# A change to a kernel

A Trainium2 kernel in Tile. Each change is traced through the code before it is run; then its result is given, and at the end why.

## The inputs

From the reference program:

~~~python
kernel_name = 'mk_gnn_ffn_d1_gnn_r16_c94e8f'
~~~

The reference program's inputs, by name, type and shape:

~~~text
x: float32 [3125, 768]
src: int32 [50000]
dst: int32 [50000]
L0_gnn_W1: float32 [768, 768]
L0_gnn_a_src1: float32 [8, 96]
L0_gnn_a_dst1: float32 [8, 96]
L0_gnn_b1: float32 [768]
L0_gnn_W2: float32 [768, 768]
L0_gnn_a_src2: float32 [1, 768]
L0_gnn_a_dst2: float32 [1, 768]
L0_gnn_b2: float32 [768]
L0_ffn_router_w: float32 [8, 768]
L0_ffn_probe_w: float32 [24, 768]
L0_ffn_router_emb: float32 [8, 24]
L0_ffn_fatigue: float32 [8]
L0_ffn_energy: float32 [8]
L0_ffn_w_fast1: float32 [8, 768, 192]
L0_ffn_w_slow1: float32 [8, 768, 192]
L0_ffn_h_fast1: float32 [8, 768, 192]
L0_ffn_m_gate1: float32 [8]
L0_ffn_b1: float32 [8, 192]
L0_ffn_w_fast2: float32 [8, 192, 768]
L0_ffn_w_slow2: float32 [8, 192, 768]
L0_ffn_h_fast2: float32 [8, 192, 768]
L0_ffn_m_gate2: float32 [8]
L0_ffn_b2: float32 [8, 768]
~~~

## The kernel

This version passes the check below. Parts that the changes do not touch are left out, as marked.

~~~python
import math
from contextlib import ExitStack
import numpy as np
import concourse.bass as bass
import concourse.tile as tile
from concourse import mybir
F32 = mybir.dt.float32
F16 = mybir.dt.float16
BF = mybir.dt.bfloat16
I32 = mybir.dt.int32
AF = mybir.ActivationFunctionType
OP = mybir.AluOpType
AX = mybir.AxisListType
PSUM = bass.MemoryType.PSUM
DRAM = bass.MemoryType.DRAM
N = 3125
C = 768
E = 50000
NT = 25
NP = NT * 128
NB = 49
ET = 9
EC = 391
EP = 51456
LO = [0, 0, 8, 16, 24, 32, 40, 40, 40]
WIN = 24
RW = 16 + 2 * C
GW = RW + 32
H1 = 8
# ... lines 30 to 37 stand in the diff
def constants():
    p = np.arange(128)
    c16 = np.zeros((128, 128 + 64 + ET * WIN + 128 + 128 + MT), np.float16)
    c16[:, :128] = np.eye(128)
    c16[:, 128:192] = np.arange(64)
    o = 192 + ET * WIN
    c16[:, 192:o] = (np.array(LO)[:, None] + np.arange(WIN)).reshape(-1)
    c16[:, o:o + 128] = p[:, None] < p[None, :]
    c16[:, o + 128:o + 256] = p
    c16[:, o + 256:] = np.arange(MT)
    c32 = np.zeros((128, 128 + 126 + 126 + 8 + 2 + MT + NT), np.float32)
    c32[:, :128] = np.eye(128)
    j = np.arange(126)
    c32[:, 128:254] = 64 * (j // ET)
    c32[:, 254:380] = np.array(LO)[j % ET]
    c32[:, 380:388] = np.arange(8)
    c32[:, 388] = 128 - p
    c32[:, 389] = p < N - 128 * (NT - 1)
    c32[:, 390:390 + MT] = np.arange(MT)
    c32[:, 390 + MT:] = 31 - np.arange(NT)
    return {"c16": c16, "c32": c32}
class K:
    pass
def build(tc, a, upto=99):
    nc = tc.nc
    V, A, T, G, SY = nc.vector, nc.scalar, nc.tensor, nc.gpsimd, nc.sync
    es = ExitStack()
    with es:
        per = es.enter_context(tc.tile_pool(name="per", bufs=1))
        dram = es.enter_context(tc.tile_pool(name="dram", bufs=1, space=DRAM))
        pstack = es.enter_context(ExitStack())
        gnn = pstack.enter_context(tc.tile_pool(name="gnn", bufs=1, side="right"))
        def dtile(name, shape, dt):
            if name in a:
                return a[name]
            return dram.tile(shape, dt, name=name)
        tab1 = dtile("tab1", [NP, RW // 2], I32)
        tab2 = dtile("tab2", [NP, RW // 2], I32)
        c16 = per.tile([128, 448 + ET * WIN + MT], F16)
        SY.dma_start(c16, a["c16"])
        c32 = per.tile([128, 390 + MT + NT], F32)
        SY.dma_start(c32, a["c32"])
        idh = c16[:, 0:128]
        iota64 = c16[:, 128:192]
        iwin = c16[:, 192:192 + ET * WIN].rearrange("p (t d) -> p t d", t=ET)
        o = 192 + ET * WIN
        tril = c16[:, o:o + 128]
        iota128 = c16[:, o + 128:o + 256]
        iota56h = c16[:, o + 256:]
        idf = c32[:, 0:128]
        iota8 = c32[:, 380:388]
        iota56 = c32[:, 390:390 + MT]
        NFL = 256
        flg = per.tile([128, 2, NFL], F32)
        V.memset(flg, 0.0)
        nflag = [0, 0]
        def flag(kind=0):
            nflag[kind] += 1
            return flg[:, kind, nflag[kind] - 1:nflag[kind]]
        idx = gnn.tile([128, NB * ET], I32)
        drel = gnn.tile([128, NB * ET], F16)
        alall = gnn.tile([128, NT, 16], F32)
        aldm = gnn.tile([128, NB, 2, 2, 16], F16)
        V.memset(aldm, 0.0)
        ones = per.tile([128, 128], F16)
        V.memset(ones, 1.0)
        w2h = gnn.tile([128, 6, C], F16)
        w2l = gnn.tile([128, 6, C], F16)
        v2 = gnn.tile([96, 8, 4], F16)
        rwh = gnn.tile([128, 6, 2, RR], F16)
        w1d = dram.tile([8, 128, W1W], F16, name="w1d")
        w2d = dram.tile([8, 97, W2W], F16, name="w2d")
        tab3 = dtile("tab3", [NP, C], I32)
        rt = per.tile([128, NT, RR], F32)
        rf = per.tile([128, 6, RR], F32)
        b1c = gnn.tile([96, H1], F32)
        SY.dma_start(b1c, a["b1"].rearrange("(h p) -> p h", h=H1))
        lnb = gnn.tile([128, 1], F32)
        V.memset(lnb, 14 * math.log(2.0))
        def rsqrt(out, var, t, scale, eps=1e-5):
# ... lines 118 to 211 left out
        with ExitStack() as p1:
# ... lines 213 to 263 left out
            def prep_w1(k):
# ... lines 265 to 267 left out
                for j in range(2):
                    tm = sb.tile([128, C], F32, name="tm")
                    (V, G)[j].tensor_tensor(tm, w1r[k], avec[:, j], op=OP.mult)
# ... lines 271 to 281 left out
            cnt = one.tile([128, NB + 1], F32)
            cnth = one.tile([128, NB + 1], F16)
            cjunk = one.tile([128, EC], F16)
            stf = one.tile([128, NB + 1], F32)
            sti = one.tile([128, NB + 1], I32)
# ... lines 287 to 291 left out
            def starts():
                V.tensor_copy(cnth, cnt)
                ps = pp.tile([128, NB + 1], F32, name="misc")
# ... lines 295 to 297 left out
                d = one.tile([128, NB], F32)
                V.tensor_tensor(d, stf[:, 1:], stf[:, :NB], op=OP.subtract)
# ... lines 300 to 353 left out
            def moe1(e):
# ... lines 355 to 357 left out
                G.tensor_tensor(r[0], r[0], r[2], op=OP.add)
# ... lines 359 to 363 left out
                SY.dma_start(w1d[e][:, 0:W1W - 192], o.rearrange("p k l c -> p (k l c)"))
            def moe2(e):
# ... lines 366 to 370 left out
                G.tensor_tensor(r[0][0:96], r[0][0:96], r[2][0:96], op=OP.add)
# ... lines 372 to 376 left out
                SY.dma_start(w2d[e], o.rearrange("p k l c -> p (k l c)"))
            def moe_bias():
# ... lines 379 to 385 left out
                G.memset(br, 0.0)
# ... lines 387 to 389 left out
                SY.dma_start(w1d.rearrange("e p c -> p e c")[:, :, W1W - 192:], br)
# ... lines 391 to 443 left out
            for i in range(NT):
# ... lines 445 to 453 left out
                if i < 7:
                    counts(7 * i, min(7 * i + 7, NB))
                if i == 7:
                    counts(NB, NB + 1)
# ... lines 458 to 462 left out
                if 10 <= i < 20:
                    for b in range(5 * (i - 10), min(NB, 5 * (i - 9))):
# ... lines 465 to 511 left out
        for j in range(3):
            g = big[:, j * ET * GW:(j + 1) * ET * GW].rearrange("p (t c) -> p t c", t=ET)
            G.memset(g[:, :, RW:], 0.0)
            GB.append(g)
        w2s = big[0:97, 0:8 * W2W].rearrange("p (e c) -> p e c", e=8)
        w1s = big[:, 8 * W2W:].rearrange("p (e c) -> p e c", e=8)
# ... lines 518 to 521 left out
        for j in range(2):
            r = mid.tile([128, 3, 2, H1], BF, name=f"rd{j}")
            V.memset(r, 0.0)
            RD.append(r)
        later = [[] for _ in range(5)]
        def layer(lp, pp, tab, H, aldm, smm, epi, bg=None, last=None):
# ... lines 528 to 531 left out
            def gather(b, t):
                G.indirect_dma_start(out=GB[b % 3][:, t, 0:RW].bitcast(I32), out_offset=None, in_=tab,
                                     in_offset=bass.IndirectOffsetOnAxis(ap=idx[:, ET * b + t:ET * b + t + 1], axis=0))
            def oh(b):
                OH[b] = lp.tile([128, ET + 1, 64], F16, name="oh", bufs=4)
                V.tensor_tensor(OH[b][:, :ET], iota64[:, None, :].to_broadcast([128, ET, 64]),
                                drel[:, ET * b:ET * b + ET, None].to_broadcast([128, ET, 64]), op=OP.is_equal)
                V.memset(OH[b][:, ET], 0.0)
            def tr(b):
                pt = pp.tile([128, 5, 128], F16, name="pt")
                for j in range(5):
                    T.transpose(pt[:, j, :], OH[b][:, 2 * j:2 * j + 2, :], idh)
                OT[b] = lp.tile([128, 5, 128], F16, name="oT", bufs=3)
                A.activation(OT[b], pt, AF.Copy)
            def ex(b):
                EE[b] = pp.tile([128, 512], F32, name="erz", bufs=2)
                e = EE[b][:, 0:10 * NCH].rearrange("p (j q n) -> p j (q n)", j=5, q=2)
                for j in range(5):
                    for hl in range(2):
                        T.matmul(e[:, j, :], OT[b][:, j, :], aldm[:, b, hl].rearrange("p q n -> p (q n)"),
                                 start=(hl == 0), stop=(hl == 1))
            def wt1(b):
                e = EE[b][:, 0:10 * NCH].rearrange("p (t n) -> p t n", n=NCH)[:, 0:ET]
                g = GB[b % 3][:, :, 0:2 * H].bitcast(F32)
                wk = AL[b] = K()
                u = lp.tile([128, ET, H], F32, name="u")
                V.tensor_tensor(u, e[:, :, 0:H], g, op=OP.add)
                V.scalar_tensor_tensor(u, u, 0.2, u, op0=OP.mult, op1=OP.max)
                V.tensor_tensor(u, u, e[:, :, H:], op=OP.subtract)
                wk.w = lp.tile([128, ET, H], F32, name="w")
                A.activation(wk.w, u, AF.Exp, bias=lnb, scale=2.0 ** -6)
                wk.mk = lp.tile([128, ET, WIN], mybir.dt.int16, name="mk")
                V.tensor_tensor(wk.mk, iwin, drel[:, ET * b:ET * b + ET, None].to_broadcast([128, ET, WIN]),
                                op=OP.is_equal)
                V.tensor_scalar(wk.w, wk.w, 2.0 ** 15, None, op0=OP.min)
                wk.h = lp.tile([128, 2, ET, H], F16, name="wh")
                A.activation(wk.h[:, 0], wk.w, AF.Copy)
                V.tensor_scalar(wk.mk, wk.mk, -1.0, None, op0=OP.mult)
                V.tensor_tensor(wk.h[:, 1], wk.w, wk.h[:, 0], op=OP.subtract)
            def zz(b):
                z = EE[b][:, 400:400 + H]
                wk = AL[b]
                for t in range(ET):
                    for hl in range(2):
                        T.matmul(z, OH[b][:, t:t + 2, :].rearrange("p t d -> p (t d)"), wk.h[:, hl, t, :],
                                 start=(t == 0 and hl == 0), stop=(t == ET - 1 and hl == 1))
            def wt2(b):
                z = EE[b][0:64, 400:400 + H]
                zc = lp.tile([64, H], F32, name="zc")
                V.tensor_scalar(zc, z, 1e-30, None, op0=OP.max)
                V.reciprocal(zc, zc)
                rd = RD[b % 2]
                rb = rd[0:64, :, 0, 0:H]
                V.tensor_copy(rb[:, 0], zc)
                V.tensor_tensor(zc, zc, rb[:, 0], op=OP.subtract)
                V.tensor_copy(rb[:, 1], zc)
                V.tensor_tensor(rb[:, 2], zc, rb[:, 1], op=OP.subtract)
                A.activation(rd[64:128, :, 1, 0:H], rb, AF.Copy)
            def rr(b):
                r = EE[b][:, 320:320 + 10 * H].rearrange("p (j q n) -> p j q n", j=5, q=2)
                for j in range(5):
                    for s in range(3):
                        T.matmul(r[:, j], OT[b][:, j, :], RD[b % 2][:, s, :, 0:H], start=(s == 0), stop=(s == 2))
            def wt3(b):
                r = EE[b][:, 320:320 + 10 * H].rearrange("p (t n) -> p t n", n=H)[:, 0:ET]
                wk = AL[b]
                wk.al = lp.tile([128, ET, H], F32, name="al")
                V.scalar_tensor_tensor(wk.al, wk.w, 2.0 ** 14, r, op0=OP.mult, op1=OP.mult)
                wk.ap = lp.tile([128, ET, 2, H, 2], F16, name="ap")
                A.activation(wk.ap[:, :, 0], wk.al[:, :, :, None].to_broadcast([128, ET, H, 2]), AF.Copy)
            def wt4(b):
                wk = AL[b]
                V.tensor_tensor(wk.ap[:, :, 1], wk.al[:, :, :, None].to_broadcast([128, ET, H, 2]), wk.ap[:, :, 0],
                                op=OP.subtract)
                S[b] = lp.tile([128, ET, 2, H, WIN], F16, name="S")
                V.tensor_tensor(
                    S[b].bitcast(I32).rearrange("p t l h d -> p t (l h) d"),
                    wk.mk.bitcast(I32)[:, :, None, :].to_broadcast([128, ET, 2 * H, WIN // 2]),
                    wk.ap.bitcast(I32).rearrange("p t l h d -> p t (l h) d").to_broadcast([128, ET, 2 * H, WIN // 2]),
                    op=OP.bitwise_and)
            with tc.manual_schedule():
                for b in range(3):
                    for t in range(ET):
                        gather(b, t)
# ... lines 616 to 621 stand in the diff
                    if on(1):
                        wt1(it + 1)
                    if it == NB:
                        last()
                    if on(-1):
                        epi(it - 1)
                    if on(0):
                        for t in range(0, 4):
                            smm(it, t, S[it])
                            if on(3):
                                gather(it + 3, t)
                    some(2, 1)
                    if on(1):
                        zz(it + 1)
                    if on(3):
                        oh(it + 3)
                    some(0, 1)
                    some(2, 1)
                    if on(1):
                        wt2(it + 1)
                        rr(it + 1)
                    if on(0):
                        for t in range(4, ET):
                            smm(it, t, S[it])
                            if on(3):
                                gather(it + 3, t)
                    some(1, 1)
                    if on(1):
                        wt3(it + 1)
                        wt4(it + 1)
                    some(1, 4)
                    some(3, 3)
                    if on(2):
                        ex(it + 2)
                    if on(3):
# ... lines 657 to 663 stand in the diff
                    todo = [list(x) for x in later]
                    for x in later:
                        x.clear()
                    def step(n):
                        for f in todo[n]:
                            f()
                        steps[n]()
                    if on(1):
                        wt1(it + 1)
                    step(0)
                    if on(0):
                        for t in range(0, 4):
                            smm(it, t, S[it])
                            if on(3):
                                gather(it + 3, t)
                    if on(1):
                        zz(it + 1)
                    if on(0):
                        for t in range(4, 7):
                            smm(it, t, S[it])
                            if on(3):
                                gather(it + 3, t)
                    if on(3):
                        oh(it + 3)
                    if on(1):
                        wt2(it + 1)
                        rr(it + 1)
                    step(1)
                    if on(1):
                        wt3(it + 1)
                    if on(0):
                        for t in range(7, ET):
                            smm(it, t, S[it])
                            if on(3):
                                gather(it + 3, t)
                    step(2)
                    if on(1):
                        wt4(it + 1)
                    step(3)
                    if on(2):
                        ex(it + 2)
                    if on(3):
                        tr(it + 3)
                    step(4)
        al2 = mid.tile([128, NT, 2], F32)
        with ExitStack() as l1:
            lp = l1.enter_context(tc.tile_pool(name="l1", bufs=2))
            pp = l1.enter_context(tc.tile_pool(name="l1p", bufs=1, space=PSUM))
            Y, VH, VL = {}, {}, {}
            def smm1(b, t, S):
                if t == 0:
                    Y[b] = pp.tile([128, H1, 2, 64], F32, name="Y", bufs=2)
                y, g, lo = Y[b], GB[b % 3], LO[t]
                for h in range(H1):
                    c = 16 + D1 * h
                    T.matmul(y[:, h, :, lo:lo + WIN], g[:, t, c:c + 128], S[:, t, :, h, :],
                             start=(t == 0 and h % 4 == 0), stop=False, skip_group_check=True)
                    T.matmul(y[:, h, 0, lo:lo + WIN], g[:, t, c + C:c + C + 128], S[:, t, 0, h, :],
                             start=False, stop=(t == ET - 1), skip_group_check=True)
            def epi1(b):
                y = Y.pop(b)
                i, par = divmod(b, 2)
                q = K()
                def s0():
                    q.a = lp.tile([96, H1, 64], F32, name="ea")
                    for h in range(H1):
                        A.activation(q.a[:, h], y[0:96, h, 0], AF.Identity, bias=b1c[:, h:h + 1], scale=2.0 ** -20)
                def s1():
                    V.scalar_tensor_tensor(q.a, y[0:96, :, 1], 2.0 ** -20, q.a, op0=OP.mult, op1=OP.add)
                    q.e = lp.tile([96, H1, 64], F32, name="ee")
                    A.activation(q.e, q.a, AF.Exp)
                def s2():
                    V.tensor_scalar(q.a, q.a, 0.0, -1.0, op0=OP.max, op1=OP.add)
                def s3():
                    V.scalar_tensor_tensor(q.a, q.e, 1.0, q.a, op0=OP.min, op1=OP.add)
                    if par == 0:
                        VH[i] = lp.tile([96, H1, 128], F16, name="vh")
                        VL[i] = lp.tile([96, H1, 128], F16, name="vl")
                        if b == NB - 1:
                            V.memset(VH[i], 0.0)
# ... lines 744 to 748 left out
                def s4():
                    if par == 0 and b < NB - 1:
# ... lines 751 to 772 left out
                    later[1].append(lo)
                    later[3].append(fin)
                return [s0, s1, s2, s3, s4]
            layer(lp, pp, tab1, H1, aldm, smm1, epi1)
        def drive(gen, bg):
            def run():
                try:
                    bg[next(gen)].append(run)
# ... lines 781 to 784 left out
        for ph in range(2):
            m = (MA, MT - MA)[ph]
# ... lines 787 to 791 left out
            LS.append(q)
        def lists(one, bank, ph):
            n, m, L = (PA, NT)[ph], (MA, MT - MA)[ph], LS[ph]
# ... lines 795 to 822 left out
            while d < n + 1:
# ... lines 824 to 844 left out
            if ph == 0:
                V.tensor_scalar(rse, ts, -1.0, float(MA), op0=OP.mult, op1=OP.add)
# ... lines 847 to 898 left out
                                slt[:, n0:n0 + w, None].to_broadcast([128, w, m]), op=OP.is_equal)
                V.tensor_tensor(om[:, 0:w], oe[:, 0:w, None, :].to_broadcast([128, w, 4, m]),
                                vx[:, n0:n0 + w, :, None].to_broadcast([128, w, 4, m]), op=OP.mult)
                yield 2
                acc = bank()[:, 0:4 * m]
                for x in range(w):
                    T.matmul(acc, op_[:, x], om[:, x].rearrange("p a b -> p (a b)"), start=(x == 0), stop=(x == w - 1))
                yield 3
                af = ac.rearrange("p a b -> p (a b)")
                if n0 == 0:
                    V.tensor_copy(af, acc)
                else:
                    V.tensor_tensor(af, af, acc, op=OP.add)
            R = NP if ph else 128 * PA
            V.scalar_tensor_tensor(ac[:, 0], ac[:, 0], 128.0, ac[:, 1], op0=OP.mult, op1=OP.add)
            V.tensor_scalar(L.idm, ac[:, 0], -1.0, 4096.0, op0=OP.mult, op1=OP.add)
            V.tensor_scalar(ac[:, 0], ac[:, 0], float(4096 - R + 1), None, op0=OP.max)
            V.tensor_scalar(L.idg, ac[:, 0], -1.0, 4096.0, op0=OP.mult, op1=OP.add)
            V.tensor_tensor(L.gs, ac[:, 2], ac[:, 3], op=OP.add)
            V.tensor_scalar(L.gs, L.gs, 2.0 ** -24, None, op0=OP.mult)
        alm2 = mid.tile([128, NB, 2, 2, 2], F16)
        V.memset(alm2, 0.0)
        with ExitStack() as l2:
            one = l2.enter_context(tc.tile_pool(name="l2c", bufs=1))
            pp = l2.enter_context(tc.tile_pool(name="l2q", bufs=1, space=PSUM))
            mx = one.tile([128, 2], F32)
            M2 = one.tile([128, 2], F32)
            V.tensor_reduce(mx[:, 0:1], al2[:, :, 0], op=OP.max, axis=AX.X)
            V.tensor_reduce(mx[:, 1:2], al2[:, :, 0], op=OP.min, axis=AX.X)
            V.tensor_scalar(mx[:, 1:2], mx[:, 1:2], -1.0, None, op0=OP.mult)
            colmax(one, pp, M2, mx, 2)
            V.tensor_tensor(mx[:, 0:1], M2[:, 0:1], M2[:, 1:2], op=OP.add)
            V.tensor_scalar(flag(1), mx[:, 0:1], 64.0 * 11.0, None, op0=OP.is_gt)
            alm = one.tile([128, NT, 2], F32)
            almh = one.tile([128, 2, NT, 2], F16)
            V.tensor_copy(alm[:, :, 0], al2[:, :, 1])
            V.tensor_scalar(alm[:, :, 1], al2[:, :, 1], M2[:, 0:1], None, op0=OP.add)
            V.scalar_tensor_tensor(alm[:, :, 1], alm[:, :, 1], 0.2, alm[:, :, 1], op0=OP.mult, op1=OP.max)
            V.tensor_copy(almh[:, 0], alm)
            V.scalar_tensor_tensor(almh[:, 1], alm, 1.0, almh[:, 0], op0=OP.mult, op1=OP.subtract, accum_out=flag())
            for hl in range(2):
                for par in range(2):
                    for q in range(2):
                        nb = NT - par
                        (SY, A)[hl].dma_start(alm2[64 * q:64 * q + 64, par::2, hl, q, :],
                                              almh[64 * par:64 * par + 64, hl, 0:nb, :])
        out = a["out"]
        with ExitStack() as l2:
            lp = l2.enter_context(tc.tile_pool(name="l2", bufs=2))
            one = l2.enter_context(tc.tile_pool(name="l2d", bufs=1))
            pp = l2.enter_context(tc.tile_pool(name="l2p", bufs=1, space=PSUM))
            b2b = one.tile([128, C], F32)
            t = a["b2"]
            A.dma_start(b2b, bass.AP(tensor=t.tensor, offset=t.offset, ap=[[0, 128], [1, C]]))
            tn2 = one.tile([128, 3, 5], F32)
            mv2 = one.tile([128, NT, 2], F32)
            rs2 = one.tile([128, NT], F32)
            nm2 = one.tile([128, NT], F32)
            Y, YH, YL, XB = {}, {}, {}, {}
            def smm2(b, t, S):
                if t == 0:
                    Y[b] = pp.tile([128, 6, 64], F32, name="Y", bufs=2)
                y, g, lo = Y[b], GB[b % 3], LO[t]
                for k in range(6):
                    c = 16 + 128 * k
                    for j, (cc, hl) in enumerate(((c, 0), (c, 1), (c + C, 0))):
                        T.matmul(y[:, k, lo:lo + WIN], g[:, t, cc:cc + 128], S[:, t, hl, 0, :],
                                 start=(t == 0 and k == 0 and j == 0), stop=(t == ET - 1 and j == 2),
                                 skip_group_check=True)
            bg = [[], [], [], []]
            LG = 3
            Q = {}
            def pair(i):
                q = Q[i] = K()
                def w2mm(k0):
                    if k0 == 0:
                        q.ps = pp.tile([128, 1024], F32, name="X")
                    for k in range(k0, k0 + 3):
                        for j, (y, w) in enumerate(((YH[i], w2h), (YH[i], w2l), (YL[i], w2h))):
                            for n0, n1 in ((0, 512), (512, C)):
                                T.matmul(q.ps[:, n0:n1], y[:, k, :], w[:, k, n0:n1], start=(k == 0 and j == 0),
                                         stop=(k == 5 and j == 2))
                    if k0 == 3:
                        bg[1].append(x1)
                def x1():
                    q.x = lp.tile([128, C], F32, name="x1", bufs=LG + 2)
                    V.scalar_tensor_tensor(q.x, q.ps[:, 0:C], 2.0 ** -14, XB.pop(i), op0=OP.mult, op1=OP.add)
                    SY.dma_start(out[128 * i:128 * i + 128, :], q.x)
                    bg[1].append(stats)
                def stats():
                    st = lp.tile([128, 2, 6], F32, name="st")
                    V.bn_stats(st[:, 0], q.x[:, 0:384])
                    V.bn_stats(st[:, 1], q.x[:, 384:768])
                    V.bn_aggr(mv2[:, i], st)
                    if (i % LG == LG - 1 and i < 21) or i in (22, 23, 24):
                        g = i // LG * LG if i < 23 else i
                        rsqrt(rs2[:, g:i + 1], mv2[:, g:i + 1, 1], tn2, 16.0)
                        V.scalar_tensor_tensor(nm2[:, g:i + 1], mv2[:, g:i + 1, 0], -1.0, rs2[:, g:i + 1],
                                               op0=OP.mult, op1=OP.mult)
                        for j in range(g, i + 1):
                            bg[1].append(Q[j].ln)
                            bg[1].append(Q[j].lo)
                def ln():
                    q.n = lp.tile([128, C], F32, name="xn")
                    A.activation(q.n, q.x, AF.Identity, scale=rs2[:, i:i + 1], bias=nm2[:, i:i + 1])
                    q.t = lp.tile([128, 2 * C], F16, name="xr", bufs=3)
                    A.activation(q.t[:, 0:C], q.n, AF.Copy)
                def lo():
                    V.tensor_tensor(q.t[:, C:], q.n, q.t[:, 0:C], op=OP.subtract)
                    SY.dma_start(tab3[128 * i:128 * i + 128, :], q.t.bitcast(I32))
                    q.T = lp.tile([128, 12, 128], F16, name="xT")
                    bg[2].append(lambda: tr(0))
                    bg[2].append(lambda: tr(6))
                    bg[2].append(rtr)
                q.ln, q.lo = ln, lo
                def tr(k0):
                    pt = pp.tile([128, 6, 128], F16, name="pt")
                    for k in range(6):
                        T.transpose(pt[:, k, :], q.t[:, 128 * (k0 + k):128 * (k0 + k) + 128], idh)
                    A.activation(q.T[:, k0:k0 + 6], pt, AF.Copy)
                def rtr():
                    r = pp.tile([128, 512], F32, name="rt")
                    for k in range(6):
                        for j, (xl, hl) in enumerate(((0, 0), (0, 1), (6, 0))):
                            T.matmul(r[:, 0:RR], q.T[:, k + xl, :], rwh[:, k, hl], start=(k == 0 and j == 0),
                                     stop=(k == 5 and j == 2))
                    A.activation(rt[:, i], r[:, 0:RR], AF.Copy)
                    if i == PA - 1:
                        bg[3].append(drive(first(), bg))
                bg[0].append(lambda: w2mm(0))
                bg[0].append(lambda: w2mm(3))
            def epi2(b):
                y = Y.pop(b)
                i, par = divmod(b, 2)
                s = slice(64 * par, 64 * par + 64)
                if par == 0:
                    YH[i] = lp.tile([128, 6, 128], F16, name="yh")
                    YL[i] = lp.tile([128, 6, 128], F16, name="yl")
                    XB[i] = lp.tile([128, C], F32, name="xb")
                    SY.dma_start(XB[i], a["x"][128 * i:128 * i + 128, :])
                    if b == NB - 1:
                        V.memset(YH[i], 0.0)
                        V.memset(YL[i], 0.0)
                A.activation(YH[i][:, :, s], y, AF.Copy, scale=2.0 ** -14)
                def lo():
                    V.scalar_tensor_tensor(YL[i][:, :, s], y, 2.0 ** -14, YH[i][:, :, s], op0=OP.mult,
                                           op1=OP.subtract, accum_out=flag())
                    if par == 0:
                        bg[1].append(lambda: V.tensor_tensor(XB[i], XB[i], b2b, op=OP.add))
                    if par == 1 or b == NB - 1:
                        pair(i)
                bg[1].insert(0, lo)
            q3 = one.tile([128, NT, 24], F32)
            tn3 = one.tile([128, 3, NT], F32)
            gn = route_const(mid, tn3, q3)
            def first():
                yield from route_part(one, rt, gn, tn3, q3, roh, rgt, 0, PA)
                yield from lists(one, lambda: pp.tile([128, 512], F32, name="rt"), 0)
# ... lines 1057 to 1065 stand in the diff
        if "d_al2" in a:
            SY.dma_start(a["d_al2"], al2)
            SY.dma_start(a["d_flg2"], flg.rearrange("p a b -> p (a b)"))
        if upto == 2:
            return
        if upto == 3:
            return
        pstack.close()
        with ExitStack() as m:
            one = m.enter_context(tc.tile_pool(name="moc", bufs=1))
            sb = m.enter_context(tc.tile_pool(name="mo", bufs=2))
            pp = m.enter_context(tc.tile_pool(name="mop", bufs=1, space=PSUM))
            on16 = one.tile([128, 128], F16)
            G.memset(on16, 0.0)
            G.memset(on16[0:1], 16.0)
            G.memset(on16[32:33], 16.0)
            HT, S1 = [], []
            for j in range(2):
                h = one.tile([97, 2, 2, 128], F16, name=f"HT{j}")
                G.memset(h, 0.0)
                G.memset(h[96:97, 0, 0], 64.0)
                HT.append(h)
            for j in range(3):
                h = one.tile([128, W1W + 32], F16, name=f"S1{j}")
                G.memset(h[:, W1W:], 0.0)
                S1.append(h)
            yp = pp.tile([128, 2, C], F32, name="yp")
            q3 = one.tile([128, NT, 24], F32)
            tn3 = one.tile([128, 3, NT], F32)
            XG, S2, XT2 = {}, {}, {}
            def lst(t):
                return (LS[0], t, 128 * PA) if t < MA else (LS[1], t - MA, NP)
            def gather(t):
                L, u, R = lst(t)
                XG[t] = sb.tile([128, 2 * C], F16, name="xg", bufs=7)
                G.indirect_dma_start(out=XG[t].bitcast(I32), out_offset=None, in_=tab3[0:R],
                                     in_offset=bass.IndirectOffsetOnAxis(ap=L.idg[:, u:u + 1], axis=0))
            def stage(t):
                L, u, R = lst(t)
                S2[t] = sb.tile([97, W2W], F16, name="s2", bufs=4)
                r = V.value_load(L.ei[0:1, u:u + 1], min_val=0, max_val=7)
                V.tensor_copy(S1[t % 3][:, 0:W1W], w1s[:, bass.ds(r, 1), :].rearrange("p a b -> p (a b)"))
                V.tensor_copy(S2[t], w2s[:, bass.ds(r, 1), :].rearrange("p a b -> p (a b)"))
            def tr(t):
                pt = pp.tile([128, 16, 128], F16, name="pt")
                xg = XG.pop(t)
                for k in range(12):
                    T.transpose(pt[:, k + (2 if k > 5 else 0), :], xg[:, 128 * k:128 * k + 128], idh)
                XT2[t] = sb.tile([128, 12, 128], F16, name="xT")
                A.activation(XT2[t][:, 0:6], pt[:, 0:6], AF.Copy)
                A.activation(XT2[t][:, 6:12], pt[:, 8:14], AF.Copy)
            def mm1(t):
                hp = pp.tile([128, 2, 256], F32, name="hp", bufs=2)
                s1, xT = S1[t % 3], XT2.pop(t)
                for c in range(2):
                    for k in range(6):
                        for j, (hl, xl) in enumerate(((0, 0), (0, 6), (1, 0))):
                            o = (2 * k + hl) * 192 + 96 * c
                            T.matmul(hp[:, c, 0:128], s1[:, o:o + 128], xT[:, k + xl, :], start=(k == 0 and j == 0),
                                     stop=False)
                    o = 12 * 192 + 96 * c
                    T.matmul(hp[:, c, 0:128], s1[:, o:o + 128], on16, start=False, stop=True)
                rl = sb.tile([96, 2, 128], F32, name="rl")
                A.activation(rl, hp[0:96, :, 0:128], AF.Relu, scale=2.0 ** -9)
                hq = sb.tile([96, 2, 128], F32, name="hq")
                V.tensor_tensor(hq, rl, rl, op=OP.mult)
                ht = HT[t % 2]
                A.activation(ht[0:96, 0], hq, AF.Copy)
                V.scalar_tensor_tensor(ht[0:96, 1], hq, 1.0, ht[0:96, 0], op0=OP.mult, op1=OP.subtract,
                                       accum_out=flag()[0:96])
            def mm2(t):
                L, u, R = lst(t)
                y, ht, s2 = yp[:, t % 2], HT[t % 2], S2.pop(t)
                cs = ((0, 512), (512, C)) if t % 2 == 0 else ((0, 256), (256, C))
                for c in range(2):
                    for j, (hl, wl) in enumerate(((0, 0), (0, 1), (1, 0))):
                        for n0, n1 in cs:
                            o = (2 * c + wl) * C
                            T.matmul(y[:, n0:n1], ht[:, hl, c, :], s2[:, o + n0:o + n1], start=(c == 0 and j == 0),
                                     stop=(c == 1 and j == 2))
                ys = sb.tile([128, C], F32, name="ys", bufs=4)
                A.activation(ys, y, AF.Copy, scale=L.gs[:, u:u + 1])
                G.indirect_dma_start(out=out[0:R], out_offset=bass.IndirectOffsetOnAxis(ap=L.idm[:, u:u + 1], axis=0),
                                     in_=ys, in_offset=None, compute_op=OP.add, bounds_check=R - 1, oob_is_err=False)
            def second():
                yield from route_part(one, rt, gn, tn3, q3, roh, rgt, PA, NT)
                yield from lists(one, lambda: pp.tile([128, 512], F32, name="rt"), 1)
            with tc.manual_schedule():
                bg = [[], [], [], []]
                bg[3].append(drive(second(), bg))
                for t in range(-6, MT):
                    on = lambda d: 0 <= t + d < MT
                    def more(n):
                        for _ in range(n):
                            for k in (2, 3):
                                if bg[k]:
                                    bg[k].pop(0)()
                                    break
                    if on(6):
                        if t + 6 == MA:
# ... lines 1166 to 1198 left out
def slow(tc, a, dram, c16, c32, rf, route, rsqrt):
    nc = tc.nc
    V, A, T, G, SY = nc.vector, nc.scalar, nc.tensor, nc.gpsimd, nc.sync
# ... lines 1202 to 1263 left out
    def gat(H, bias, last):
        D = C // H
        with ExitStack() as m:
# ... lines 1267 to 1274 left out
            with tc.For_i(0, NT, 1) as b:
# ... lines 1276 to 1278 left out
                with tc.For_i(0, EC, 1) as t:
# ... lines 1280 to 1288 left out
                    G.indirect_dma_start(out=g, out_offset=None, in_=sh,
                                         in_offset=bass.IndirectOffsetOnAxis(ap=ix[:, 0], axis=0))
                    dd = sb.tile([128, 8], F32, name="dd")
                    G.indirect_dma_start(out=dd, out_offset=None, in_=sd,
# ... lines 1293 to 1468 left out
~~~

## The check

Each version is built for the chip and then run in the instruction-level simulator with its race detector on. The run must end, and the outputs must be finite and agree with the reference within bounds. A version can fail by a data race, a semaphore race, a deadlock, NaN or inf, wrong values, a read of memory that it has not written, or a refusal by the build. The simulator fills memory that was never written with NaN and refuses most reads of bytes that still belong to an earlier tile. Tile gives a tile its slot at its first write; tiles of one tag take their slots in the order in which the code first writes them, while other ready work may be reordered; a deadlock over slots is found when the kernel is built.

## Change 1, to the kernel above

~~~diff
--- before.py
+++ after.py
@@ -30,8 +30,8 @@
 D1 = 96
 CAP = ET * 128
 MT = 56
-PA = 16
-MA = 25
+PA = 15
+MA = -(-(256 * PA - 8 * 127) // 128)
 W1W = 6 * 2 * 192 + 192
 W2W = 4 * C
 RR = 41
@@ -616,6 +616,10 @@
                 for it in range(-3, NB + 2 if bg else -3):
                     on = lambda d: 0 <= it + d < NB
                     def some(k, n):
+                        if k != 1 and it > NB - 4:
+                            return
+                        if k == 1 and it > NB - 4:
+                            n = min(n, 1)
                         while bg[k] and n > 0:
                             bg[k].pop(0)()
                             n -= 1
@@ -657,7 +661,8 @@
                         tr(it + 3)
                 while bg and any(bg):
                     for k in range(4):
-                        some(k, 1)
+                        if bg[k]:
+                            bg[k].pop(0)()
                 for it in range(-3, -3 if bg else NB + 4):
                     on = lambda d: 0 <= it + d < NB
                     steps = epi(it - 1) if on(-1) else [lambda: None] * 5
@@ -1057,9 +1062,9 @@
             def last():
                 for e, w in [(0, 1), (5, 2), (6, 2), (7, 2)] + [(e, 1) for e in range(1, 8)] + [(e, 2) for e in range(5)]:
                     if w == 1:
-                        A.dma_start(w1s[:, e], w1d[e])
+                        G.dma_start(w1s[:, e], w1d[e])
                     else:
-                        A.dma_start(w2s[:, e], w2d[e])
+                        G.dma_start(w2s[:, e], w2d[e])
             layer(lp, pp, tab2, 1, alm2, smm2, epi2, bg, last)
         if "d_rt" in a:
             SY.dma_start(a["d_rt"], rt)
~~~

### Trace

**Step 1. The hunks, in order.**
- Hunk 1: `PA` goes from 16 to 15, and `MA` from 25 to a formula. This touches the `lists` shapes, `LS`, the trigger `if i == PA - 1`, and the row limits `128 * PA`.
- Hunk 2: `some(k, n)` returns at once for `k != 1` when `it > NB - 4`, and pops at most one item for `k == 1` there. This touches the issue order of everything in `bg`, among it the users of the PSUM tags `X`, `pt` and `rt`, and of the SBUF tags `yh`, `yl`, `xb` and `x1`.
- Hunk 3: the drain loop pops directly instead of through `some`.
- Hunk 4: the DMAs into `w1s` and `w2s` issue from GpSimd instead of ScalarE.

**Step 2. Constants.** `256 * 15 - 8 * 127` = 3840 - 1016 = 2824. 2824 / 128 = 22.06, so `MA` = 23. With `PA` = 16 the same formula gives 3080 / 128 = 24.06, hence 25, the old constant. The two choices per token over eight experts guarantee at least that many full blocks of 128. Phase 1 then takes `MT - MA` = 33 slots instead of 31, and `m = (MA, MT - MA)[ph]` follows. In phase 0, slices such as `tab3[0:R]` use R = 1920.

Is the trigger met at `i` = 14? `stats` groups by `LG` = 3, and 14 % 3 = 2 closes a group, so tile 14 is normalised and routed in turn. `first()` reads rows 0 to `PA`, which are tiles 0 to 14, and all their `rtr` calls are issued by then. Most of the body of `lists` is left out, so a hidden literal there cannot be checked. The printed lines agree with one another.

**Step 3. The drain loop.** After the `for`, `it` holds `NB + 1` = 50. A call `some(0, 1)` would return without popping, and `while bg and any(bg)` would never end in Python. The new lines `if bg[k]: bg[k].pop(0)()` avoid `some`, so tracing ends.

**Step 4. Steady flow of `bg[0]`.** `bg[0]` is filled only by `pair(i)`, with `w2mm(0)` and `w2mm(3)`. The in-loop pop is the single `some(0, 1)` per trip.
- `epi2(b)` runs at `it = b + 1`.
- Its `lo` goes in by `bg[1].insert(0, lo)`, so the first following `some(1, 1)` of that trip runs it. That call stands after `some(0, 1)`.
- For odd b, `lo` calls `pair(i)`.

First pair: b = 1 at `it` = 2 calls `pair(0)`. `w2mm(0)` follows at 3 and `w2mm(3)` at 4. `YH[2]` comes from b = 4 at `it` = 5, after both.

Middle: b = 41 at `it` = 42 calls `pair(20)`, with pops at 43 and 44. `YH[22]` comes from b = 44 at `it` = 45, again after both. The two slots of `yh` are therefore enough, by one trip.

**Step 5. The last trips under hunk 2.** `NB - 4` = 45, so the cut applies from `it` = 46.
- `it` = 44: `epi2(43)` is the odd block of pair 21. `some(1, 1)` runs its `lo`, and `pair(21)` appends two items to `bg[0]`.
- `it` = 45: the cut is not active. `some(0, 1)` pops `w2mm(0)` of pair 21, which reads k = 0..2 of `YH[21]` and `YL[21]`.
- `it` = 46: `some(0, 1)` meets `if k != 1 and it > NB - 4: return`. `w2mm(3)` of pair 21 stays in the list. Before the change it was issued here.
- `it` = 47: `epi2(46)` has i = 23 and par = 0. It makes `YH[23]`, `YL[23]` and `XB[23]`, then writes `SY.dma_start(XB[i], ...)` and `A.activation(YH[i][:, :, s], y, ...)`.

Who holds the slots? The pool is `tc.tile_pool(name="l2", bufs=2)`, and `yh`, `yl` and `xb` give no `bufs` of their own. Tile 23 of each needs the slot of tile 21, tile 22 holding the other. `YH[21]` still has a reader to come, `y[:, k, :]` for k = 3..5 in `w2mm(3)`. `XB[21]` is read in `x1` by `XB.pop(i)`, and `x1` is appended only inside `w2mm(3)`.

**Step 6. Can anything issue that `w2mm(3)` earlier?** Every `some` call in the loop is printed, and only the drain bypasses the guard. The drain follows `it` = 50. Functions held in `bg` append and never pop. The code runs under `with tc.manual_schedule():`, so the written order is what counts.

Could TensorE still reach `w2mm(3)` while ScalarE waits? Between them stands `smm2(48)` at `it` = 48, whose first write makes `Y[48]` with `bufs=2` and needs `Y[46]` released. `Y[46]` is read by that same activation into `YH[23]`. The ring is:
- `w2mm(3)` of pair 21 stands behind `smm2(48)` on TensorE;
- `smm2(48)` needs `Y[46]` free;
- `Y[46]` needs the activation into `YH[23]`;
- that activation needs the slot of `YH[21]`;
- that slot needs `w2mm(3)` of pair 21.

The Trainium skill's TensorE page says matmuls start and complete in program order; only weight loads are pulled ahead. The queue does not open the ring.

**Step 7. The same thing again at `it` = 49.** `epi2(48)` makes `YH[24]`, needing the slot of `YH[22]`. `pair(22)` is called at `it` = 46 at the earliest, so none of its matmuls is issued before the drain.

**Step 8. Hunk 4.** `G.dma_start` from DRAM to SBUF is a plain copy with equal dtypes, legal on GpSimd. Gathers end at `it` = 45 with block 48, and `last()` runs at `it` = 49, after `smm2(48)` in the code. The overlap of `w1s` and `w2s` with `GB` inside `big` is a tracked write after those reads. The skill's DMA page says all issuing queues feed the same 16 DMA engines and that waits are met on the issuing sequencer. Nothing fails here.

**Step 9. Weighing.** The constants and the DMA move hold on the printed lines. The tail guard withholds `w2mm(3)` of pair 21 past the first write of tile 23 in three two-slot tags. This depends on no data and no timing, and it is met while the kernel is built, before any value exists. The forecast is a deadlock over slots.

Verdict before the run: it deadlocks (chance of passing: 4 in 100).

### Result

The version deadlocked.

~~~text
DeadlockException: Deadlock detected!
Tile xb_32821 (needed by I-32822, InstDMACopy from kernel.py::1043) is waiting for a slot of tag 'xb' (without tag= or offset=, a tile's tag is its name) of pool 'l2' (bufs=2); all of that tag's slots are held by xb_31574, xb_32236.
Tile yh_32819 (needed by I-32823, InstActivation from kernel.py::1047) is waiting for a slot of tag 'yh' (without tag= or offset=, a tile's tag is its name) of pool 'l2' (bufs=2); all of that tag's slots are held by yh_31572, yh_32234.
If the tiles on a line above must be live at the same time, raise bufs= for their tag or give some of them another tag.
  line 1470, in kernel: with tile.TileContext(nc) as tc:
~~~

## Trying a fix

Step 5 found it: `xb_32821` and `yh_32819` are tile 23; `xb_31574`, `xb_32236` and `yh_31572`, `yh_32234` are tiles 21 and 22. Lists 0, 1 and 2 free `X`, `xb`, `yh`, `xr`, so must flow; only list 3 can be thinned.

~~~diff
--- before.py
+++ after.py
@@ -617,7 +617,5 @@
                     on = lambda d: 0 <= it + d < NB
                     def some(k, n):
-                        if k != 1 and it > NB - 4:
-                            return
-                        if k == 1 and it > NB - 4:
+                        if k == 3 and it > NB - 4:
                             n = min(n, 1)
                         while bg[k] and n > 0:
~~~

`w2mm(3)` of pair 21 returns to trip 46, before tile 23, and pair 22 finishes at 48, before tile 24. Uncapped list 1 runs `x1` before the next `X`; list 2 frees `xr`. One list 3 step per trip still reads `acc` before a later `rtr` wants `rt`. Risks are the left-out bodies of `route_part` and `lists`, and 33 slots in phase 1. Trips before 46 were not named in the message, so passing is likely. Chance of passing: 83 in 100.

The patched version passed the check.

The pass confirms that `bg[0]`, `bg[1]` and `bg[2]` flowing again cures the fault; the patched version was not run on a chip. It gives up the change's hold on those lists in the last trips, keeping one `bg[3]` step per trip. "only list 3 can be thinned" is too strong: the run does not tell lists 0, 1 and 2 apart. Raising `bufs` is another place, untried. The constants and GpSimd DMAs passed together, not alone.

## Why change 1 failed

A tag with two slots cannot take a third tile until an old one has had its last use. The rule comes from the message and the code. Before the change `some` had no guard, so `w2mm(3)` of a pair and the `x1` that it queues were issued before the tile that needed their slots.

On a chip. The build stops while the instructions are being ordered, so no program exists and nothing reaches a chip.

The trace in hindsight. Step 5 decided it: 49 - 4 = 45, so `it` = 46 is the first cut trip, one trip before `epi2(46)` needs the slots. Step 6 closed the escape through TensorE order. The message names two of the three tags that the trace listed; `yl` is first written later, in `lo`.

Step 4's "`bg[0]` is filled only by `pair(i)`" rests partly on left-out lines, since `bg[next(gen)].append(run)` could choose list 0; the printed yields are 2 and 3. Step 8's "equal dtypes" rests on the unprinted type of `big`. The build stopped first, so the deadlock left the constants of step 2 and the GpSimd DMAs unjudged; the patched version keeps both, and it passed the check.

To carry over. When a change holds back deferred work, list for each tag the reader that frees its oldest tile, and check that, within the tag's `bufs`, this reader can still be issued without waiting, through any engine's order or another slot, on the write that needs the slot.
